# Ordering of the reused FFN activation buffer `g` between Vector SiLU and Pool quantization in a four-stage, pair-pipelined transformer kernel

A Trainium2 kernel in raw Bass, reviewed for correctness before it was run.

## The reference

~~~python
import numpy as np
import jax
import jax.numpy as jnp
def _softmax(x, axis=-1):
    return jax.nn.softmax(x, axis=axis)
def _gelu(x):
    return jax.nn.gelu(x, approximate=True)
def _silu(x):
    return jax.nn.silu(x)
def _sigmoid(x):
    return jax.nn.sigmoid(x)
def _layernorm(x, axis=-1, eps=1e-05):
    m = jnp.mean(x, axis=axis, keepdims=True)
    v = jnp.var(x, axis=axis, keepdims=True)
    return (x - m) / jnp.sqrt(v + eps)
def _scatter_add(tgt, idx, src, axis=0):
    return tgt.at[idx].add(src)
def _segment_sum(src, seg, n):
    return jax.ops.segment_sum(src, seg, n)
kernel_name = 'mk_early_fusion_d1_tok_img1024_r4_4797b3'
def setup_inputs(seed: int=0):
    np.random.seed(seed)
    _w = jnp.asarray
    def _rec_inputs():
        import jax
        import jax.numpy as jnp
        _rk = jax.random.key(seed)
        x = -0.00016672 + 0.999947 * jax.random.normal(jax.random.fold_in(_rk, 1), (16, 3, 96, 96), jnp.float32)
        txt = 0.00180885 + 1.15405 * jax.random.normal(jax.random.fold_in(_rk, 2), (16, 128, 256), jnp.float32)
        return (x, txt)
    x, txt = _rec_inputs()
    def _L0_tok_setup():
        import jax, jax.numpy as jnp
        import numpy as np
        B, C, H, W = (64, 3, 96, 96)
        P = 16
        HP, WP = (H // P, W // P)
        N = HP * WP
        F = C * P * P
        D = 256
        key = jax.random.key(seed)
        k1, k2, k3, k4, k5 = jax.random.split(key, 5)
        data = jax.random.normal(k1, (B, C, H, W), dtype=jnp.float32)
        lim = 1.0 / np.sqrt(F)
        W_lin = jax.random.uniform(k2, (D, F), minval=-lim, maxval=lim, dtype=jnp.float32)
        b_lin = jax.random.uniform(k3, (D,), minval=-lim, maxval=lim, dtype=jnp.float32)
        class_token = jax.random.normal(k4, (1, 1, D), dtype=jnp.float32)
        position_embeddings = jax.random.normal(k5, (1, N + 1, D), dtype=jnp.float32)
        return {'data': data, 'W_lin': W_lin, 'b_lin': b_lin, 'class_token': class_token, 'position_embeddings': position_embeddings}
    _L0_tok_all = _L0_tok_setup()
    _L0_tok_in = {k: v for k, v in _L0_tok_all.items() if k in ('W_lin', 'b_lin', 'class_token', 'position_embeddings')}
    del _L0_tok_all
    def _L0_attn_setup():
        import jax, jax.numpy as jnp
        import numpy as np
        import math
        B, S, D = (2, 512, 256)
        HQ, HKV = (16, 4)
        HD = D // HQ
        N_REP = HQ // HKV
        WINDOW = 64
        ROPE_BASE = 10000.0
        def _rope(x):
            s, hd = (x.shape[1], x.shape[-1])
            inv_freq = 1.0 / ROPE_BASE ** (jnp.arange(0, hd, 2, dtype=jnp.float32) / hd)
            ang = jnp.arange(s, dtype=jnp.float32)[:, None] * inv_freq
            cos = jnp.cos(ang)[None, :, None, :].astype(x.dtype)
            sin = jnp.sin(ang)[None, :, None, :].astype(x.dtype)
            x1, x2 = (x[..., ::2], x[..., 1::2])
            out = jnp.stack([x1 * cos - x2 * sin, x1 * sin + x2 * cos], axis=-1)
            return out.reshape(x.shape)
        key = jax.random.key(seed)
        ks = jax.random.split(key, 5)
        sc = 0.02
        return {'x': jax.random.normal(ks[0], (B, S, D), dtype=jnp.float32), 'Wq': jax.random.normal(ks[1], (D, HQ * HD), dtype=jnp.float32) * sc, 'Wk': jax.random.normal(ks[2], (D, HKV * HD), dtype=jnp.float32) * sc, 'Wv': jax.random.normal(ks[3], (D, HKV * HD), dtype=jnp.float32) * sc, 'Wo': jax.random.normal(ks[4], (HQ * HD, D), dtype=jnp.float32) * sc}
    _L0_attn_all = _L0_attn_setup()
    _L0_attn_in = {k: v for k, v in _L0_attn_all.items() if k in ('Wq', 'Wk', 'Wv', 'Wo')}
    del _L0_attn_all
    def _L0_ffn_setup():
        import jax, jax.numpy as jnp
        import numpy as np
        B, S, D_MODEL, D_HIDDEN = (4, 512, 256, 1024)
        def act_quant(x):
            scale = 127.0 / jnp.clip(jnp.max(jnp.abs(x), axis=-1, keepdims=True), 1e-05)
            return jnp.clip(jnp.round(x * scale), -128, 127) / scale
        def weight_quant(w):
            scale = 1.0 / jnp.clip(jnp.mean(jnp.abs(w)), 1e-05)
            return jnp.clip(jnp.round(w * scale), -1, 1) / scale
        def bit_linear(x, w):
            xq = x + jax.lax.stop_gradient(act_quant(x) - x)
            wq = w + jax.lax.stop_gradient(weight_quant(w) - w)
            return jnp.einsum('bsd,hd->bsh', xq, wq)
        def depthwise_conv1d(x_bcl, w, b):
            y = jax.lax.conv_general_dilated(x_bcl, w, window_strides=(1,), padding=[(1, 1)], dimension_numbers=('NCH', 'OIH', 'NCH'), feature_group_count=x_bcl.shape[1])
            return y + b[None, :, None]
        key = jax.random.key(seed)
        ks = jax.random.split(key, 5)
        lim1 = 1.0 / np.sqrt(D_MODEL)
        lim2 = 1.0 / np.sqrt(D_HIDDEN)
        limc = 1.0 / np.sqrt(3.0)
        return {'x': jax.random.normal(ks[0], (B, S, D_MODEL), dtype=jnp.float32), 'w1': jax.random.uniform(ks[1], (D_HIDDEN, D_MODEL), jnp.float32, -lim1, lim1), 'conv_w': jax.random.uniform(ks[2], (D_HIDDEN, 1, 3), jnp.float32, -limc, limc), 'conv_b': jax.random.uniform(ks[3], (D_HIDDEN,), jnp.float32, -limc, limc), 'w2': jax.random.uniform(ks[4], (D_MODEL, D_HIDDEN), jnp.float32, -lim2, lim2)}
    _L0_ffn_all = _L0_ffn_setup()
    _L0_ffn_in = {k: v for k, v in _L0_ffn_all.items() if k in ('w1', 'conv_w', 'conv_b', 'w2')}
    del _L0_ffn_all
    return {'x': x, 'txt': txt, 'L0_tok_W_lin': _L0_tok_in['W_lin'], 'L0_tok_b_lin': _L0_tok_in['b_lin'], 'L0_tok_class_token': _L0_tok_in['class_token'], 'L0_tok_position_embeddings': _L0_tok_in['position_embeddings'], 'L0_attn_Wq': _L0_attn_in['Wq'], 'L0_attn_Wk': _L0_attn_in['Wk'], 'L0_attn_Wv': _L0_attn_in['Wv'], 'L0_attn_Wo': _L0_attn_in['Wo'], 'L0_ffn_w1': _L0_ffn_in['w1'], 'L0_ffn_conv_w': _L0_ffn_in['conv_w'], 'L0_ffn_conv_b': _L0_ffn_in['conv_b'], 'L0_ffn_w2': _L0_ffn_in['w2']}
def reference(x, txt, L0_tok_W_lin, L0_tok_b_lin, L0_tok_class_token, L0_tok_position_embeddings, L0_attn_Wq, L0_attn_Wk, L0_attn_Wv, L0_attn_Wo, L0_ffn_w1, L0_ffn_conv_w, L0_ffn_conv_b, L0_ffn_w2):
    import jax
    import jax.numpy as jnp
    def _L0_tok_ref(data, W_lin, b_lin, class_token, position_embeddings):
        import jax, jax.numpy as jnp
        import numpy as np
        B, C, H, W = (64, 3, 96, 96)
        P = 16
        HP, WP = (H // P, W // P)
        N = HP * WP
        F = C * P * P
        D = 256
        b = data.shape[0]
        x = data.reshape(b, C, HP, P, WP, P)
        x = x.transpose(0, 2, 4, 1, 3, 5).reshape(b, N, F)
        x = jnp.einsum('bnf,df->bnd', x, W_lin) + b_lin
        cls = jnp.broadcast_to(class_token, (b, 1, D))
        out = jnp.concatenate([cls, x], axis=1) + position_embeddings
        return out
    def _L0_attn_ref(x, Wq, Wk, Wv, Wo):
        import jax, jax.numpy as jnp
        import numpy as np
        import math
        B, S, D = (2, 512, 256)
        HQ, HKV = (16, 4)
        HD = D // HQ
        N_REP = HQ // HKV
        WINDOW = 64
        ROPE_BASE = 10000.0
        def _rope(x):
            s, hd = (x.shape[1], x.shape[-1])
            inv_freq = 1.0 / ROPE_BASE ** (jnp.arange(0, hd, 2, dtype=jnp.float32) / hd)
            ang = jnp.arange(s, dtype=jnp.float32)[:, None] * inv_freq
            cos = jnp.cos(ang)[None, :, None, :].astype(x.dtype)
            sin = jnp.sin(ang)[None, :, None, :].astype(x.dtype)
            x1, x2 = (x[..., ::2], x[..., 1::2])
            out = jnp.stack([x1 * cos - x2 * sin, x1 * sin + x2 * cos], axis=-1)
            return out.reshape(x.shape)
        b, s, _ = x.shape
        xq = (x @ Wq).reshape(b, s, HQ, HD)
        xk = (x @ Wk).reshape(b, s, HKV, HD)
        xv = (x @ Wv).reshape(b, s, HKV, HD)
        xq = _rope(xq)
        xk = _rope(xk)
        keys = jnp.repeat(xk, N_REP, axis=2)
        values = jnp.repeat(xv, N_REP, axis=2)
        scores = jnp.einsum('bqhd,bkhd->bhqk', xq, keys) / math.sqrt(HD)
        idx = jnp.arange(s)
        mask = jnp.abs(idx[:, None] - idx[None, :]) <= WINDOW // 2
        scores = jnp.where(mask[None, None], scores, -jnp.inf)
        attn = jax.nn.softmax(scores.astype(jnp.float32), axis=-1).astype(xq.dtype)
        ctx = jnp.einsum('bhqk,bkhd->bqhd', attn, values).reshape(b, s, HQ * HD)
        return ctx @ Wo
    def _L0_ffn_ref(x, w1, conv_w, conv_b, w2):
        import jax, jax.numpy as jnp
        import numpy as np
        B, S, D_MODEL, D_HIDDEN = (4, 512, 256, 1024)
        def act_quant(x):
            scale = 127.0 / jnp.clip(jnp.max(jnp.abs(x), axis=-1, keepdims=True), 1e-05)
            return jnp.clip(jnp.round(x * scale), -128, 127) / scale
        def weight_quant(w):
            scale = 1.0 / jnp.clip(jnp.mean(jnp.abs(w)), 1e-05)
            return jnp.clip(jnp.round(w * scale), -1, 1) / scale
        def bit_linear(x, w):
            xq = x + jax.lax.stop_gradient(act_quant(x) - x)
            wq = w + jax.lax.stop_gradient(weight_quant(w) - w)
            return jnp.einsum('bsd,hd->bsh', xq, wq)
        def depthwise_conv1d(x_bcl, w, b):
            y = jax.lax.conv_general_dilated(x_bcl, w, window_strides=(1,), padding=[(1, 1)], dimension_numbers=('NCH', 'OIH', 'NCH'), feature_group_count=x_bcl.shape[1])
            return y + b[None, :, None]
        h = bit_linear(x, w1)
        h = depthwise_conv1d(h.transpose(0, 2, 1), conv_w, conv_b)
        h = h.transpose(0, 2, 1)
        h = jax.nn.silu(h)
        return bit_linear(h, w2)
    h = _L0_tok_ref(x, L0_tok_W_lin, L0_tok_b_lin, L0_tok_class_token, L0_tok_position_embeddings)
    h = jnp.concatenate([h, txt], axis=1)
    h = h + _L0_attn_ref(_layernorm(h, axis=-1), L0_attn_Wq, L0_attn_Wk, L0_attn_Wv, L0_attn_Wo)
    h = h + _L0_ffn_ref(_layernorm(h, axis=-1), L0_ffn_w1, L0_ffn_conv_w, L0_ffn_conv_b, L0_ffn_w2)
    return h
_drawn_inputs = setup_inputs
def setup_inputs(seed=0):
    import zlib
    import numpy as np
    out = dict(_drawn_inputs(seed))
    spreads = {}
    factors = {'L0_tok_b_lin': 6.412,
     'L0_attn_Wq': 8.0,
     'L0_attn_Wk': 8.0,
     'L0_attn_Wv': 4.575,
     'L0_attn_Wo': 4.749}
    for name, (base, spread) in spreads.items():
        noise = np.random.default_rng([zlib.crc32(name.encode()), seed]).standard_normal(out[name].shape)
        drawn = base * np.exp(spread * noise) if base else spread * noise
        out[name] = jnp.asarray(drawn.astype(out[name].dtype))
    for name, factor in factors.items():
        out[name] = (out[name] * factor).astype(out[name].dtype)
    return out
~~~

## The kernel before

This version failed with a data race:

~~~text
RaceCondition: Single-core race (core 0)
WRITE(shared) without proper synchronization with prior op READ(shared) which is Pool instruction #333, but this WRITE is only synchronized with Pool instructions through #332.
Prior Instruction I-594 :  PL TensorScalarPtr wait:S[gq_made1]>=7 out=[dt.float32@shared_set+5160:[[9224, 110], [1, 1024]]] in=[dt.float32@shared_set+4136:[[9224, 110], [1, 1024]], dt.float32@am2_set+8:[[15, 110], [1, 1]], 12582912] op0=AluOpType.mult reverse0=False op1=AluOpType.add reverse1=False apply_transpose=False is_tensor_scalar_addr=False is_scalar_tensor_tensor=False is_tensor_tensor_scan=False negate_second_output=False  update:S[g_rounded2]++1
Current Instruction I-2076 : DVE TensorScalarPtr wait:S[tanhed]>=57 out=[dt.float32@shared_set+2088:[[9224, 110], [1024, 3], [1, 128]]] in=[dt.float32@shared_set+1320:[[9224, 110], [1, 384]], 1, dt.float32@bank6_set:[[512, 110], [1, 384]]] op0=AluOpType.add reverse0=False op1=AluOpType.mult reverse1=False apply_transpose=False is_tensor_scalar_addr=False is_scalar_tensor_tensor=True is_tensor_tensor_scan=False negate_second_output=False  update:S[silued]++1
~~~

Parts that the change does not touch are left out, as marked.

~~~python
import numpy as np
from contextlib import ExitStack
import concourse.bass as bass
from concourse import mybir
F32 = mybir.dt.float32
BF16 = mybir.dt.bfloat16
F32R = mybir.dt.float32r
U16 = mybir.dt.uint16
ALU = mybir.AluOpType
ACT = mybir.ActivationFunctionType
AX = mybir.AxisListType
B = 16
CH, IMG, PATCH = 3, 96, 16
GRID = IMG // PATCH
NPATCH = GRID * GRID
TXT = 128
SEQ = 1 + NPATCH + TXT
D = 256
HQ, HKV, HD = 16, 4, 16
REP = HQ // HKV
HALF_WINDOW = 32
HID = 1024
LN_EPS = 1e-5
QMAX = 127.0
CLIP_MIN = 1e-5
PAIRS = B // 2
T = 2 * SEQ
NT = 3
TT = T // NT
KD = D // 128
MH = HID // 128
QB = 30
NB = T // QB
QP = REP * QB
KW = QB + 2 * HALF_WINDOW
SLOTS = 4
GROUPS = [range(g, min(g + SLOTS, NB)) for g in range(0, NB, SLOTS)]
VSTRIDE = 2 * HD
QK = HKV * HD
QGROUPS = REP + 1
KROWS = 2 * CH * PATCH
HALFP = PATCH // 2
NTOK = B * NPATCH
TOKT = -(-NTOK // 128)
LAST_TOK = NTOK - 128 * (TOKT - 1)
MAGIC = 12582912.0
NEG = -1e30
def key_start(j):
    return min(max(QB * j - HALF_WINDOW, 0), T - KW)
C_ID = 0
C_SEL = C_ID + 128
C_ROPE = C_SEL + HKV
C_KVM = C_ROPE + NT * 2 * HD
C_ONE = C_KVM + HKV
C_END = C_ONE + 128
STEP = 12
EMBED, NORM1 = 0, 1
TURN_XN, PROJECT_QK, ROPE = 2, 3, 3
TURN_Q = (5, 6, 8, 9, 10, 10)
PROJECT_V = (9, 11)
V_SPLIT = 8
SCORES = 11
TURN_P, CONTEXT = SCORES + 1, SCORES + 2
CTX_END = [CONTEXT + js[-1] for js in GROUPS]
PICK = [t + 1 for t in CTX_END]
TURN_INV = [t + 1 for t in PICK]
PROJECT_OUT = TURN_INV[-1] + 1
NORM2 = PROJECT_OUT + NT
TURN_XQ = NORM2 + 2
UP = TURN_XQ + 1
TURN_Y, SILU = UP + 2, UP + 3
SCALES2 = SILU + MH
DOWN = SCALES2 + 1
class Counts:
    def __init__(self, eng, n, loads=1):
        self.eng, self.n, self.per_load, self.known, self.older = eng, n, 16 * loads, {}, None
    def value(self, factor, less=0):
        if isinstance(self.n, int):
            return self.n * factor - less
        if (factor, less) not in self.known:
            if less:
                self.known[factor, less] = self.eng.snap(self.value(factor) - less)
# ... lines 83 to 98 left out
def in_flight(eng, pairs, loads=1):
    ages = [None if n is None else Counts(eng, n, loads) for n in pairs]
    for young, old in zip(ages, ages[1:]):
        if young is not None:
            young.older = old
    return ages
def due(ages, slot, start, count=1):
    times = [(n, slot + STEP * age - start) for age, n in enumerate(ages) if n is not None]
    return [(n, k) for n, k in times if 0 <= k < count]
def run_pairs(eng, step, loads=1):
# ... lines 109 to 141 left out
def build(nc, x, txt, w_lin, b_lin, cls, pos, wq, wk, wv, wo, w1, conv_w, conv_b, w2, consts, maskbits, out):
    with ExitStack() as ctx:
        def sb(name, shape, dt=F32):
            return ctx.enter_context(nc.sbuf_tensor(name, shape, dt))
        def sem(name):
            return ctx.enter_context(nc.semaphore(name))
        def sems(name, n):
            return [sem(f"{name}{k}") for k in range(n)]
        tok_dram = nc.dram_tensor("tok_scratch", (NTOK, D), F32, kind="Internal").ap()
# ... lines 151 to 242 left out
        banks = [ctx.enter_context(nc.psum_tensor(f"bank{k}", [128, 512], F32)) for k in range(8)]
        S_BANK, PT_BANK, C_BANK, N_BANK, F_BANK, Z_BANK, YT_BANK, G_BANK = banks
        LAST_Q = 2 * NT - 1
# ... lines 246 to 265 left out
        NG = len(GROUPS)
# ... lines 267 to 276 left out
        max2, clip2, inv2, scale2 = sem("max2"), sem("clip2"), sem("inv2"), sem("scale2")
        g_rounded, gq_made = sems("g_rounded", NT), sems("gq_made", NT)
        gqT_turned, gqT_kept, down_done = sems("gqT_turned", NT), sems("gqT_kept", NT), sems("down_done", NT)
        ffn_added, undo2 = sems("ffn_added", NT), sem("undo2")
        stored = sem("stored")
        LOADS_PER_PAIR = 6
        WEIGHT_LOADS = KD * REP + 4
# ... lines 284 to 295 left out
        def _(sp):
# ... lines 297 to 330 left out
            def step(ages, nxt):
                young, att, ffn, leaving = (ages + [None] * 3)[:4]
                if nxt is not None:
                    sp.wait_ge(embedded, young.pair)
                    load(nxt)
                if att is not None:
                    if ffn is not None:
                        sp.wait_ge(h1_made[NT - 1], ffn.pair)
                    sp.wait_ge(h0_young_in, att.dma)
                    sp.dma_start(h0[:, :, :], h0_young[:, :, :]).then_inc(h0_in, 16)
                if young is not None:
                    sp.wait_ge(embedded, young.pair)
                    if att is not None:
                        sp.wait_ge(h0_in, att.dma)
                    sp.dma_start(h0_young[:, :, :], emb[:, :, :]).then_inc(h0_young_in, 16)
                if ffn is not None:
                    sp.wait_ge(h1_made[NT - 1], ffn.pair)
                    if leaving is not None:
                        sp.wait_ge(ffn_added[NT - 1], leaving.pair)
                    sp.dma_start(h1_old[:, :, :], h1[:, :, :]).then_inc(h1_old_in, 16)
                if leaving is not None:
                    sp.wait_ge(ffn_added[NT - 1], leaving.pair)
                    sp.dma_start(out_v[leaving.pair - 1], osb[:, :, :]).then_inc(stored, 16)
# ... lines 354 to 361 left out
        def _(pool):
# ... lines 363 to 387 left out
            def embed(n):
                pool.wait_ge(hin_loaded, n.loads)
                if n.older is not None:
                    pool.wait_ge(h0_young_in, n.older.dma)
                nc.gpsimd.tensor_tensor(emb[:, :, :], hin[:, :, :], base[:, :, :], ALU.add).then_inc(embedded, 1)
            def rstd(n, var, ve, rs, done):
# ... lines 394 to 427 left out
            def quant_g(n, t):
# ... lines 429 to 431 left out
                nc.gpsimd.tensor_scalar(gr, g[:, t, :], am2[:, 2, t:t + 1], MAGIC,
                                        ALU.mult, ALU.add).then_inc(g_rounded[t], 1)
                wait_apart(pool, g_rounded[t], n.pair)
                nc.gpsimd.tensor_scalar(gq[:, t, :], gr, -MAGIC, 1.0,
                                        ALU.add, ALU.mult).then_inc(gq_made[t], 1)
# ... lines 437 to 455 left out
                            spread_inv(n, k)
                    for n, t in due(ages, s, SCALES2, NT):
                        quant_g(n, t)
                    for n, t in due(ages, s, ROPE, NT):
                        rope(n, t)
            run_pairs(pool, step, LOADS_PER_PAIR)
        @block.scalar
        def _(act):
            for s in range(4):
                act.wait_ge(wl_turned, s + 1)
                dt, px = s // 2, 4 * (s % 2)
                nc.scalar.copy(wlT[:, px:px + 4, dt * 128:(dt + 1) * 128],
                               banks[s][0:KROWS, :].rearrange("p (x d) -> p x d", x=4)).then_inc(wl_kept, 1)
            for s in range(4):
                act.wait_ge(w_turned, s + 1)
                src = banks[4 + s][:, :].bitcast(BF16)
                if s < 2:
                    dst = w1T[:, s, :]
                else:
                    t = s - 2
                    dst = w2T[:, :, t * 128:(t + 1) * 128]
                    src = src.rearrange("p (m d) -> p m d", m=MH)
                nc.scalar.copy(dst, src).then_inc(w_kept, 1)
            act.wait_ge(wts_in, 16 * WEIGHT_LOADS)
            act.wait_ge(zeroed, 3)
            def keep_xnT(n, k):
                act.wait_ge(xnT_turned[k], n.pair)
                nc.scalar.copy(xnT[:, k, :], F_BANK[:, 0:T]).then_inc(xnT_kept[k], 1)
            def keep_qk(n, t):
                act.wait_ge(qk_done[t], n.pair)
                nc.scalar.copy(qk[:, t, :], F_BANK[0:TT, 0:QGROUPS * QK]).then_inc(qk_kept[t], 1)
            def keep_v(n, part):
                j0, j1 = ((0, V_SPLIT), (V_SPLIT, NB))[part]
                act.wait_ge(v_done[part], n.pair)
                nc.scalar.copy(vw[:, j0:j1, :, 0:HD],
                               F_BANK[0:KW, 0:(j1 - j0) * QK].rearrange("p (j k h) -> p j k h", k=HKV, h=HD)
                               ).then_inc(v_kept[part], 1)
            def keep_q(n, load):
                t, dst = load // 2, (q_hl, q_lh)[load % 2]
                act.wait_ge(qT_turned[load], n.pair)
                nc.scalar.copy(dst[:, t * TT:(t + 1) * TT, :].bitcast(F32R),
                               (S_BANK if load == LAST_Q else F_BANK)[:, 0:REP * TT].rearrange("p (r c) -> p c r", r=REP)
                               ).then_inc(qT_kept[load], 1)
            def keep_k(n):
                act.wait_ge(kT_turned, n.pair)
                for kv in range(HKV):
                    o = nc.scalar.activation(kbd[:, kv, :].bitcast(F32R), F_BANK[:, 0:T], ACT.Copy,
                                             scale=kvmask[:, kv:kv + 1])
                o.then_inc(kbd_kept, 1)
            def keep_mid(n):
                act.wait_ge(sT_done, n.pair)
                nc.scalar.copy(sT[:, :], YT_BANK[:, 0:T]).then_inc(sT_kept, 1)
                act.wait_ge(xqT_turned, n.pair)
                nc.scalar.copy(xqT[:, :, :],
                               Z_BANK[:, :].bitcast(BF16)[:, 0:KD * T].rearrange("p (k c) -> p k c", k=KD)
                               ).then_inc(xqT_kept, 1)
            def mid(n, m):
                act.wait_ge(dequanted, n.tile(m))
                nc.scalar.activation(u[:, m % 4, :].rearrange("p (b s) -> p b s", b=2), hp[:, m % 4, :, 1:SEQ + 1],
                                     ACT.Identity, bias=cb[:, m:m + 1], scale=cw[:, m, 1:2]).then_inc(mid_tap, 1)
            def tanh(n, m):
                act.wait_ge(y_turned, n.tile(m))
                if m >= 2:
                    act.wait_ge(silued, n.tile(m - 2))
                nc.scalar.activation(th[:, m % 2, :], YT_BANK[0:TT, 0:NT * 128], ACT.Tanh,
                                     scale=0.5).then_inc(tanhed, 1)
            def exp(n, j):
                act.wait_ge(shifted, n.block(j))
                if j >= 3:
                    act.wait_ge(p_turned, n.block(j - 3))
                nc.scalar.activation(pr[:, j % 3, :], sm[:, j % 3, :], ACT.Exp,
                                     scale=HD ** -0.5).then_inc(exped, 1)
            def keep_pT(n, j):
                act.wait_ge(p_turned, n.block(j))
                nc.scalar.copy(pT[:, j % 3, :], PT_BANK[0:KW, 0:HKV * QP]).then_inc(pT_kept, 1)
            def keep_ctx(n, k):
                js = GROUPS[k]
                act.wait_ge(ctx_done[k], n.pair)
                nc.scalar.copy(ctxT[:, js[0] * QB:(js[-1] + 1) * QB, :],
                               C_BANK[:, 0:len(js) * QP].rearrange("p (q r) -> p q r", r=REP)).then_inc(ctx_kept[k], 1)
            def keep_gqT(n, t):
                act.wait_ge(gqT_turned[t], n.pair)
                if t == 2:
                    act.wait_ge(down_done[0], n.pair)
                nc.scalar.copy(gqT[:, t % 2, :], G_BANK[:, :].bitcast(BF16)[:, 0:MH * TT]).then_inc(gqT_kept[t], 1)
            def step(ages):
                for s in range(STEP):
                    for n, j in due(ages, s, SCORES + 1, NB):
                        exp(n, j)
                    for n, m in due(ages, s, TURN_Y, MH):
                        tanh(n, m)
                    for n, _ in due(ages, s, TURN_XN):
                        keep_xnT(n, 0)
                    for n, t in due(ages, s, PROJECT_QK, 2):
                        keep_qk(n, 2 * t)
                    for load in range(2 * NT - 1):
                        for n, _ in due(ages, s, TURN_Q[load]):
                            keep_q(n, load)
                    for n, t in due(ages, s, DOWN, NT):
                        keep_gqT(n, t)
                    for n, m in due(ages, s, UP, MH):
                        mid(n, m)
                    for n, j in due(ages, s, TURN_P, NB):
                        keep_pT(n, j)
                    for n, _ in due(ages, s, TURN_XN):
                        keep_xnT(n, 1)
                    for n, _ in due(ages, s, PROJECT_QK):
                        keep_qk(n, 1)
                    for n, _ in due(ages, s, TURN_Q[-1]):
                        keep_q(n, 2 * NT - 1)
                        keep_k(n)
                    for part in range(2):
                        for n, _ in due(ages, s, PROJECT_V[part]):
                            keep_v(n, part)
                    for n, _ in due(ages, s, TURN_XQ):
                        keep_mid(n)
                    for k in range(NG):
                        for n, _ in due(ages, s, CTX_END[k]):
                            keep_ctx(n, k)
            run_pairs(act, step)
        @block.vector
        def _(dve):
            link_count = [0]
            def link(o):
                link_count[0] += 1
                o.then_inc(setup_chain, 1)
                dve.wait_ge(setup_chain, link_count[0])
            dve.wait_ge(consts_in, 16)
            nc.vector.tensor_copy(identb[:, :], ident).then_inc(identb_made, 1)
            dve.wait_ge(w12_in, 32)
            nc.vector.tensor_reduce(wabs[:, 0:1], w1n[:, :, :], axis=AX.XY, op=ALU.add, apply_absolute_value=True)
            nc.vector.tensor_reduce(wabs[:, 1:2], w2n[:, :, :], axis=AX.XY, op=ALU.add,
                                    apply_absolute_value=True).then_inc(w_absed, 1)
            dve.wait_ge(w_sumall, 1)
            link(nc.vector.tensor_scalar(wstat[:, 0:2], banks[7][:, 0:2], 1.0 / (HID * D), CLIP_MIN,
                                         ALU.mult, ALU.max))
            nc.vector.tensor_scalar(w1s[:, :], wstat[:, 0:1], 1.0 / QMAX, None, ALU.mult)
            nc.vector.tensor_scalar(w2s[:, :], wstat[:, 1:2], 0.5 / QMAX, None, ALU.mult)
            link(nc.vector.reciprocal(wstat[:, 2:4], wstat[:, 0:2]))
            for n, (w, q) in enumerate(((w1n, w1q), (w2n, w2q))):
                link(nc.vector.tensor_scalar(w[:, :, :], w[:, :, :], wstat[:, 2 + n:3 + n], MAGIC, ALU.mult, ALU.add))
                link(nc.vector.tensor_scalar(w[:, :, :], w[:, :, :], MAGIC, 1.0, ALU.subtract, ALU.min))
                nc.vector.tensor_scalar(q[:, :, :], w[:, :, :], -1.0, None, ALU.max).then_inc(w_ternary, 1)
            dve.wait_ge(cls_in, 16 * 5)
            for s in range(TOKT):
                rows = 128 if s < TOKT - 1 else LAST_TOK
                dve.wait_ge(tok_summed, s + 1)
                nc.vector.tensor_tensor(tokp[0:rows, s, :], banks[s % 4][0:rows, 0:D], blin[0:rows, :],
                                        ALU.add).then_inc(tok_kept, 1)
            dve.wait_ge(zeroed, 3)
            def stats_of(n, h, st, mv, ve, stats, aggr, var):
                for t in range(NT):
                    o = nc.vector.bn_stats(st[:, t, :], h[:, t, :])
                o.then_inc(stats, 1)
                wait_apart(dve, stats, n.pair)
                for t in range(NT):
                    o = nc.vector.bn_aggr(mv[:, t, :], st[:, t, :])
                o.then_inc(aggr, 1)
                dve.wait_ge(aggr, n.pair)
                nc.vector.tensor_scalar(ve[:, :], mv[:, :, 1], LN_EPS, None, ALU.add).then_inc(var, 1)
            def norm1(n):
                dve.wait_ge(rstd1, n.pair)
                for t in range(NT):
                    o = nc.vector.tensor_scalar(xn[:, t, :], emb[:, t, :], mv1[:, t, 0:1], rs1[:, t:t + 1],
                                                ALU.subtract, ALU.mult)
                o.then_inc(xn_made, 1)
            def norm2(n):
                dve.wait_ge(rstd2, n.pair)
                for t in range(NT):
                    o = nc.vector.tensor_scalar(xn2[:, t, :], h1[:, t, :], mv2[:, t, 0:1], rs2[:, t:t + 1],
                                                ALU.subtract, ALU.mult)
                o.then_inc(xn2_made, 1)
                dve.wait_ge(xn2_made, n.pair)
                nc.vector.tensor_reduce(am1[:, 0, :], xn2[:, :, :], axis=AX.X, op=ALU.max,
                                        apply_absolute_value=True).then_inc(max1, 1)
                dve.wait_ge(max1, n.pair)
                nc.vector.tensor_scalar(am1[:, 1, :], am1[:, 0, :], CLIP_MIN, None, ALU.max).then_inc(clip1, 1)
                dve.wait_ge(clip1, n.pair)
                nc.vector.reciprocal(am1[:, 3, :], am1[:, 1, :]).then_inc(inv1, 1)
                dve.wait_ge(inv1, n.pair)
                nc.vector.tensor_scalar(am1[:, 2, :], am1[:, 3, :], QMAX, None, ALU.mult).then_inc(scale1, 1)
                for t in range(NT):
                    o = nc.vector.tensor_scalar(diag[:, t * TT:(t + 1) * TT], ident[0:TT, 0:TT], am1[:, 1, t:t + 1],
                                                w1s[0:TT, 0:1], ALU.mult, ALU.mult)
                o.then_inc(diag_made, 1)
            def dequant(n, m):
                dve.wait_ge(up_done, n.tile(m))
                if m == 0:
                    dve.wait_ge(sT_kept, n.pair)
                nc.vector.tensor_tensor(hp[:, m % 4, :, 1:SEQ + 1],
                                        Z_BANK[:, 0:T].rearrange("p (b s) -> p b s", b=2),
                                        sT[:, :].rearrange("p (b s) -> p b s", b=2), ALU.mult).then_inc(dequanted, 1)
            def tap(n, m, side, after, done):
                dve.wait_ge(after, n.tile(m))
                u_v = u[:, m % 4, :].rearrange("p (b s) -> p b s", b=2)
                nc.vector.scalar_tensor_tensor(out=u_v, in0=hp[:, m % 4, :, side:side + SEQ],
                                               scalar=cw[:, m, side:side + 1], in1=u_v,
                                               op0=ALU.mult, op1=ALU.add).then_inc(done, 1)
            def silu(n, m):
                dve.wait_ge(tanhed, n.tile(m))
                nc.vector.scalar_tensor_tensor(out=g[:, :, m * 128:(m + 1) * 128],
                                               in0=th[:, m % 2, :].rearrange("p (t c) -> p t c", t=NT), scalar=1.0,
                                               in1=YT_BANK[0:TT, 0:NT * 128].rearrange("p (t c) -> p t c", t=NT),
                                               op0=ALU.add, op1=ALU.mult).then_inc(silued, 1)
            def scales2(n):
                dve.wait_ge(silued, n.tile(MH - 1))
                nc.vector.tensor_reduce(am2[:, 0, :], g[:, :, :], axis=AX.X, op=ALU.max,
                                        apply_absolute_value=True).then_inc(max2, 1)
                dve.wait_ge(max2, n.pair)
                nc.vector.tensor_scalar(am2[:, 1, :], am2[:, 0, :], 2 * CLIP_MIN, None, ALU.max).then_inc(clip2, 1)
                dve.wait_ge(clip2, n.pair)
                nc.vector.reciprocal(am2[:, 3, :], am2[:, 1, :]).then_inc(inv2, 1)
                dve.wait_ge(inv2, n.pair)
                nc.vector.tensor_scalar(am2[:, 2, :], am2[:, 3, :], QMAX, None, ALU.mult).then_inc(scale2, 1)
                nc.vector.tensor_scalar(am2[:, 4, :], am2[:, 1, :], w2s[0:TT, 0:1], None, ALU.mult).then_inc(undo2, 1)
            def row_max(n, j):
                dve.wait_ge(scored, n.block(j))
                nc.vector.tensor_reduce(mx[:, j % 4, :],
                                        S_BANK[0:QP, 0:HKV * KW].rearrange("p (k c) -> p k c", k=HKV),
                                        axis=AX.X, op=ALU.max).then_inc(maxed, 1)
            def shift(n, j):
                dve.wait_ge(maxed, n.block(j))
                if j >= 3:
                    dve.wait_ge(exped, n.block(j - 3))
                nc.vector.tensor_tensor(sm[:, j % 3, :].rearrange("p (k c) -> p k c", k=HKV),
                                        S_BANK[0:QP, 0:HKV * KW].rearrange("p (k c) -> p k c", k=HKV),
                                        mx[:, j % 4, :].unsqueeze(2).to_broadcast([QP, HKV, KW]),
                                        ALU.subtract).then_inc(shifted, 1)
            def invert_sums(n, k):
                cnt = len(GROUPS[k]) * HKV
                dve.wait_ge(sums_picked[k], n.pair)
                nc.vector.reciprocal(rcp[:, k % 2, 0:cnt], N_BANK[0:QP, 0:cnt]).then_inc(sums_inv[k], 1)
            def norm_ctx(n, k):
                js = GROUPS[k]
                span = slice(js[0] * QB, (js[-1] + 1) * QB)
                dve.wait_ge(inv_turned[k], n.pair)
                nc.vector.tensor_tensor(ctxn[:, span, :], ctxT[:, span, :],
                                        N_BANK[:, 0:len(js) * QP].rearrange("p (c r) -> p c r", r=REP),
                                        ALU.mult).then_inc(ctx_normed[k], 1)
            def stats1_of(n):
                dve.wait_ge(embedded, n.pair)
                stats_of(n, emb, st1, mv1, ve1, stats1, aggr1, var1)
            def stats2_of(n):
                for t in range(NT):
                    dve.wait_ge(h1_made[t], n.pair)
                stats_of(n, h1, st2, mv2, ve2, stats2, aggr2, var2)
            def add_att(n, t):
                dve.wait_ge(wo_done[t], n.pair)
                if t == 0:
                    dve.wait_ge(h0_in, n.dma)
                    if n.older is not None:
                        dve.wait_ge(h1_old_in, n.older.dma)
                nc.vector.tensor_tensor(h1[:, t, :], N_BANK[0:TT, 0:D], h0[:, t, :],
                                        ALU.add).then_inc(h1_made[t], 1)
            def add_ffn(n, t):
                dve.wait_ge(down_done[t], n.pair)
                if t == 0:
                    dve.wait_ge(undo2, n.pair)
                    dve.wait_ge(h1_old_in, n.dma)
                    dve.wait_ge(stored, n.dma)
                o = nc.vector.scalar_tensor_tensor(out=osb[:, t, :], in0=G_BANK[0:TT, 0:D], scalar=am2[:, 4, t:t + 1],
                                                   in1=h1_old[:, t, :], op0=ALU.mult, op1=ALU.add)
                o.then_inc(ffn_added[t], 1)
            def step(ages):
                for s in range(STEP):
                    for n, m in due(ages, s, SILU, MH):
                        silu(n, m)
                    for n, j in due(ages, s, SCORES, NB):
                        row_max(n, j)
                    for n, m in due(ages, s, UP, MH):
                        dequant(n, m)
                    for n, j in due(ages, s, SCORES, NB):
                        shift(n, j)
                    for n, _ in due(ages, s, EMBED):
                        stats1_of(n)
                    for n, _ in due(ages, s, NORM1):
                        norm1(n)
                    for n, _ in due(ages, s, NORM2):
                        stats2_of(n)
                    for n, m in due(ages, s, UP + 1, MH):
                        tap(n, m, 0, mid_tap, left_tap)
                    for n, m in due(ages, s, UP + 1, MH):
                        tap(n, m, 2, left_tap, conv_done)
                    for n, _ in due(ages, s, NORM2):
                        norm2(n)
                    for n, t in due(ages, s, DOWN + 1, NT):
                        add_ffn(n, t)
                    for n, t in due(ages, s, PROJECT_OUT, NT):
                        add_att(n, t)
                    for n, _ in due(ages, s, SCALES2):
                        scales2(n)
                    for k in range(NG):
                        for n, _ in due(ages, s, PICK[k]):
                            invert_sums(n, k)
                        for n, _ in due(ages, s, TURN_INV[k]):
                            norm_ctx(n, k)
            run_pairs(dve, step)
        @block.tensor
        def _(pe):
            pe.wait_ge(consts_in, 16)
            pe.wait_ge(wlin_in, 16)
            for s in range(4):
                dt, px0 = s // 2, 4 * (s % 2)
                for n in range(4):
                    o = nc.tensor.transpose(banks[s][0:KROWS, n * 128:(n + 1) * 128], wlin[:, dt, px0 + n::HALFP], ident)
                o.then_inc(wl_turned, 1)
            pe.wait_ge(w_absed, 1)
            nc.tensor.matmul(banks[7][:, 0:2], ones, wabs[:, :], start=True, stop=True).then_inc(w_sumall, 1)
            pe.wait_ge(wl_kept, 4)
            pe.wait_ge(img_in, 16 * 2 * CH * GRID)
            for s in range(TOKT):
                rows = 128 if s < TOKT - 1 else LAST_TOK
                if s >= 4:
                    pe.wait_ge(tok_kept, s - 3)
                for px in range(HALFP):
                    at = HALFP + px + s * 128 * PATCH
                    o = nc.tensor.matmul(banks[s % 4][0:rows, 0:D],
                                         img[:, at:at + PATCH * (rows - 1) + 1:PATCH],
                                         wlT[:, px, :], start=(px == 0), stop=(px == HALFP - 1))
                o.then_inc(tok_summed, 1)
            pe.wait_ge(identb_made, 1)
            for s in range(4):
                pe.wait_ge(w_ternary, 1 if s < 2 else 2)
                dst = banks[4 + s][:, :].bitcast(BF16)
                for m in range(MH):
                    src = w1q[:, m, s * 128:(s + 1) * 128] if s < 2 else w2q[:, s - 2, m * 128:(m + 1) * 128]
                    o = nc.tensor.transpose(dst[:, m * 128:(m + 1) * 128], src, identb[:, :])
                o.then_inc(w_turned, 1)
            pe.wait_ge(w_kept, 4)
            pe.wait_ge(tok_kept, TOKT)
            pe.wait_ge(wts_in, 16 * WEIGHT_LOADS)
            pe.wait_ge(wo_in, 16 * HKV)
            pe.wait_ge(maskbits_in, 16)
            pe.wait_ge(zeroed, 3)
            def turn_xn(n, k):
                if k == 0:
                    pe.wait_ge(xn_made, n.pair)
                    if n.older is not None:
                        pe.wait_ge(v_kept[1], n.older.pair)
                else:
                    pe.wait_ge(xnT_kept[k - 1], n.pair)
                for t in range(NT):
                    o = nc.tensor.transpose(F_BANK[:, t * TT:(t + 1) * TT],
                                            xn[:, t, k * 128:(k + 1) * 128], ident[0:TT, 0:TT])
                o.then_inc(xnT_turned[k], 1)
            def project_qk(n, t):
                pe.wait_ge(xnT_kept[KD - 1] if t == 0 else qk_kept[t - 1], n.pair)
                for k in range(KD):
                    o = nc.tensor.matmul(F_BANK[0:TT, 0:QGROUPS * QK], xnT[:, k, t * TT:(t + 1) * TT],
                                         wqk[:, k, :], start=(k == 0), stop=(k == KD - 1))
                o.then_inc(qk_done[t], 1)
            def project_v(n, part):
                j0, j1 = ((0, V_SPLIT), (V_SPLIT, NB))[part]
                pe.wait_ge(kbd_kept if part else qT_kept[3], n.pair)
                for j in range(j0, j1):
                    k0 = key_start(j)
                    for k in range(KD):
                        o = nc.tensor.matmul(F_BANK[0:KW, (j - j0) * QK:(j - j0 + 1) * QK],
                                             xnT[:, k, k0:k0 + KW], wv_sb[:, k, :],
                                             start=(k == 0), stop=(k == KD - 1))
                o.then_inc(v_done[part], 1)
            def turn_q(n, load):
                t, part = load // 2, load % 2
                if part == 0:
                    pe.wait_ge(q_split[t], n.pair)
                if load == LAST_Q:
                    if n.older is not None:
                        pe.wait_ge(shifted, n.older.block(NB - 1))
                else:
                    last_user = {0: qk_kept[NT - 1], 4: v_kept[0]}
                    pe.wait_ge(last_user.get(load, qT_kept[load - 1]), n.pair)
                for r in range(REP):
                    o = nc.tensor.transpose((S_BANK if load == LAST_Q else F_BANK)[:, r * TT:(r + 1) * TT],
                                            qsp[:, t, r, part:part + 2, :].rearrange("p a c -> p (a c)"),
                                            ident[0:TT, 0:TT])
                o.then_inc(qT_turned[load], 1)
            def turn_k(n):
                pe.wait_ge(qT_kept[LAST_Q - 1], n.pair)
                for t in range(NT):
                    o = nc.tensor.transpose(F_BANK[:, t * TT:(t + 1) * TT],
                                            qsp[:, t, REP, 0:2, :].rearrange("p a c -> p (a c)"), ident[0:TT, 0:TT])
                o.then_inc(kT_turned, 1)
            def spread_scale(n):
                pe.wait_ge(diag_made, n.pair)
                if n.older is not None:
                    pe.wait_ge(silued, n.older.tile(MH - 1))
                nc.tensor.matmul(YT_BANK[:, 0:T], ones[0:TT, :], diag[:, :], start=True, stop=True).then_inc(sT_done, 1)
            def turn_xq(n):
                pe.wait_ge(xq_made, n.pair)
                dst = Z_BANK[:, :].bitcast(BF16)
                for k in range(KD):
                    for t in range(NT):
                        o = nc.tensor.transpose(dst[:, k * T + t * TT:k * T + (t + 1) * TT],
                                                xq[:, t, k * 128:(k + 1) * 128], identb[0:TT, 0:TT])
                o.then_inc(xqT_turned, 1)
            def up(n, m):
                if m == 0:
                    pe.wait_ge(xqT_kept, n.pair)
                else:
                    pe.wait_ge(dequanted, n.tile(m - 1))
                for k in range(KD):
# ... lines 857 to 859 left out
            def turn_y(n, m):
                pe.wait_ge(conv_done, n.tile(m))
                if m == 0:
                    pe.wait_ge(sT_kept, n.pair)
                else:
                    pe.wait_ge(silued, n.tile(m - 1))
# ... lines 866 to 905 left out
            def pick_row_sums(n, k):
                pe.wait_ge(ctx_kept[k], n.pair)
                if k:
                    pe.wait_ge(ctx_normed[k - 1], n.pair)
                elif n.older is not None:
                    pe.wait_ge(h1_made[NT - 1], n.older.pair)
                for c, j in enumerate(GROUPS[k]):
                    o = nc.tensor.matmul(N_BANK[0:QP, c * HKV:(c + 1) * HKV], ctxT[:, j * QB:(j + 1) * QB, :],
# ... lines 914 to 984 left out
_INS = ['x', 'txt', 'L0_tok_W_lin', 'L0_tok_b_lin', 'L0_tok_class_token', 'L0_tok_position_embeddings',
        'L0_attn_Wq', 'L0_attn_Wk', 'L0_attn_Wv', 'L0_attn_Wo', 'L0_ffn_w1', 'L0_ffn_conv_w', 'L0_ffn_conv_b',
        'L0_ffn_w2']
def kernel(**inputs):
# ... lines 989 to 995 left out
    for name, a in [(n, inputs[n]) for n in _INS] + [("consts", table), ("masks", masks)]:
        a = _np.ascontiguousarray(a)
        arrays[f"in_{name}"] = a
        args.append(nc.dram_tensor(f"in_{name}", a.shape, _mybir.dt.from_np(a.dtype), kind="ExternalInput").ap())
    out = nc.dram_tensor("out", (B, SEQ, D), F32, kind="ExternalOutput").ap()
# ... lines 1001 to 1004 left out
~~~

## The change

The kernel runs eight batch pairs through a software pipeline, with up to four pairs in flight and a new one started every 12 slots. The SiLU output `g` is a single buffer that Vector fills tile by tile and Pool then quantizes for the second bit-linear layer. The change makes the first SiLU tile of a pair wait until Pool has rounded the last third of the previous pair's `g`. The whole buffer is then free before any of it is rewritten.

~~~diff
--- before.py
+++ after.py
@@ -652,8 +652,10 @@
                                                scalar=cw[:, m, side:side + 1], in1=u_v,
                                                op0=ALU.mult, op1=ALU.add).then_inc(done, 1)
             def silu(n, m):
                 dve.wait_ge(tanhed, n.tile(m))
+                if m == 0 and n.older is not None:
+                    dve.wait_ge(g_rounded[NT - 1], n.older.pair)
                 nc.vector.scalar_tensor_tensor(out=g[:, :, m * 128:(m + 1) * 128],
                                                in0=th[:, m % 2, :].rearrange("p (t c) -> p t c", t=NT), scalar=1.0,
                                                in1=YT_BANK[0:TT, 0:NT * 128].rearrange("p (t c) -> p t c", t=NT),
                                                op0=ALU.add, op1=ALU.mult).then_inc(silued, 1)
~~~

## The check

The check is the build for the chip, then a run in the instruction-level simulator with its race detector on. The run must end, and the outputs must be finite and agree with the reference within bounds. The ways it can end:

A. it passes
B. a data race: two accesses to the same memory (SBUF, PSUM or DRAM) that nothing orders, a PSUM bank conflict among them
C. a semaphore race: a wait that different increments can meet, or an increment or clear that is not ordered with a wait and can change what the wait sees
D. deadlock or hang: instructions wait on each other for ever, whether the build finds the cycle, the simulator stops, or the run times out
E. NaN or inf turns up in an output or on the way
F. wrong values: finite, but they differ from the reference by more than the check allows
G. a read of memory that was never written or still holds another tile's data, or an access out of bounds
H. the build refuses the kernel: no space, an operand or instruction that the hardware rules do not allow, or a check of the builder such as low-precision accumulation
I. the chip stops the program with an error

## The review, before the run

**Schedule.** NB = 11, so the constants give PROJECT_OUT = 26, NORM2 = 29, UP = 32, TURN_Y = 34, SILU = 35, SCALES2 = 43 and DOWN = 44. With STEP = 12, `silu(n+1, 0)` falls at age 2, s = 11. The previous pair is then at age 3: `quant_g` at s = 7, 8, 9 and `add_ffn` at s = 9, 10, 11. Vector issues `silu` first in a slot, so `silu(n+1, 0)` precedes `add_ffn(n, 2)`.

**The reported race.** `add_ffn(n, 1)` waits `down_done[1]`, which carries order only through `quant_g(n, 1)`. That matches "through #332". The read of `g[:, 2, :]` is #333.
- While a younger pair exists, `norm_ctx(k=1)` at s = 10 probably supplies the missing order. In the drain that pair is absent, which explains why only pair 8 was caught (`tanhed>=57` is 7*8+1).

**The new wait.** `dve.wait_ge(g_rounded[NT - 1], n.older.pair)` waits for 7 when n = 8. #333 itself carries `update:S[g_rounded2]++1`, so the wait covers that read.
- t = 0 and t = 1: the Trainium skill's GPSIMD reference says consecutive Pool instructions are no barrier between cores. Here #333 waits `gq_made1>=7`, and t = 1's second operation follows its own `g_rounded` wait. The t = 0 link is in elided lines, but the old report already shows order through #332.
- Tiles m = 1..7 follow m = 0 in Vector order, so one wait per pair is enough.

**Is `older` right?** m = 0 is always at age 2, so `older` is the age-3 pair. It is None only for pair 1. In step 10 the pairs are 8 and 7, so the guard is active where the race was. `n.older.pair` is a value that Vector already uses for `scales2`.

**Semaphore.** Only Pool increments `g_rounded[2]`, once per pair. The eighth increment needs `scale2` of pair 8, which comes after this SiLU. No foreign increment can meet the wait. Several engines waiting on one semaphore is already normal here (`silued`).

**Deadlock.** Pool's `quant_g(n, 2)` at s = 9 needs `scale2` (Vector s = 7) and its own earlier work. Nothing visible makes Pool at s ≤ 9 need Vector at s = 11. Vector would wait for `down_done[2]`, a later event, in the same slot anyway.

**Drain after the old stopping point.** This is the least trusted place, because the earlier run never got past it and some waits are elided.
- `th`: `tanh` waits `silued` of m-2. For m = 0, PE's chain already passes `silued` of the older pair.
- YT_BANK: `turn_y(m)` waits `silued(m-1)`, and SiLU waits `tanhed`.
- Z_BANK: `up(m)` waits `dequanted(m-1)`.
- `u` and `hp`: the four-deep reuse is ordered through `up_done`, `dequanted` and `mid_tap`, with no younger pair needed.
- `am2`, `gr`, `gq`, `gqT`, G_BANK for pair 8: all are written in or after `scales2` of pair 8. Vector reaches that after `add_ffn(7, 2)`, hence after `down_done[2]` of pair 7.
- G_BANK inside a pair: `turn_gq` is elided. The per-third `ffn_added` semaphores suggest that PE waits on them, and pairs 1 to 6 ran through this code.
- `osb` and `h1_old`: `add_ffn` waits `stored` and `h1_old_in`. SP waits `ffn_added[NT - 1]` before overwriting `h1_old` or storing.

**Numerics.** `g` is 2·silu. `2 * CLIP_MIN` and `0.5 / QMAX` compensate. MAGIC rounding and the ternary clipping match the reference. Quantized integers are exact in bf16. The change alters no value. Values were never compared in the failed run, so a small risk remains.

**Build.** One more register-valued wait of a kind already used, with no new storage or operand.

Chances: A 82%, B 8%, C 1%, D 2%, E 1%, F 4%, G 1%, H 1%, I 0%.

Forecast: A

## The result

The version passed the check.

## Why

The old report names the conflict completely. Pool's rounding in `quant_g` read 1024 elements from `shared_set+4136`, and Vector wrote three runs of 128 from `shared_set+2088`, 1024 apart. The read starts 2048 elements after the write's base, so it is `g[:, 2, :]`, and the third run of the write begins exactly there. `tanhed>=57` is 7*8+1, which is the first SiLU tile of pair 8. `gq_made1>=7` makes the reader the t = 2 rounding of pair 7.

**What orders it now.** The new line is `dve.wait_ge(g_rounded[NT - 1], n.older.pair)`. The reading instruction itself carries `update:S[g_rounded2]++1`, so the seventh increment is that read's completion. Tiles 1 to 7 write later in Vector's own order, so one wait at m = 0 covers them.

**The other reads of `g`.**
- The second third: `gq_made[1]` comes from an operation behind `wait_apart(pool, g_rounded[t], n.pair)`, and the t = 2 rounding waits for it.
- The first third: part of its chain is left out. The old report already counted Vector as synchronized through #332, so only #333 was missing.
- `scales2` also reads `g`, on Vector itself, and `dve.wait_ge(max2, n.pair)` follows that read before any later SiLU.

**Which pair.** Slot 35 is age 2, s = 11. The older neighbour is at age 3, and its three roundings fall at s = 7, 8 and 9. The guard `n.older is not None` skips only pair 1, which has no earlier reader.

**No deadlock.** In Vector's order, `silu(n+1, 0)` comes before `add_ffn(n, 2)` in the same slot. The older pair's `scale2` was issued at s = 7, earlier still, so Pool's t = 2 rounding has its input without any later Vector instruction.

**Slips that would break it (not run).**
- `g_rounded[NT - 2]` would leave the t = 2 read unordered, the same race.
- `n.pair` in place of `n.older.pair` would hang. `silu(n, 0)` stands before `scales2(n)` in Vector's order. It would wait for Pool's t = 2 rounding of the same pair, which needs the `scale2` that Vector has not yet issued.
- A wait without the guard would fail on pair 1, whose `older` is None.

The two runs decide the main point. The only difference is the guarded wait, and the race is gone. Addresses and arithmetic are unchanged, and the outputs agree with the reference.

Not settled: why the detector named pair 8 and none before it. A younger pair's `norm_ctx` at s = 10 would supply the order for earlier pairs if it is fed through a PE `turn_inv` issued behind a wait on Pool's t = 2 work. That fits the counts, but the linking lines are left out. The runs also do not show how much time the wait costs.

## On a chip

The Trainium skill's GPSIMD reference says that the eight Pool cores are not held together by program order and that completion means all eight are done, so a wait on the reader's own increment is the form that should hold on silicon. The simulator pass leaves open what the extra wait costs in time. No chip run is shown.

## The review in hindsight

The forecast was right. The deciding step was tying the wait to the reading instruction: "#333 itself carries `update:S[g_rounded2]++1`, so the wait covers that read", together with the check that `older` is pair 7 when pair 8 writes. It also carried the trace past the old stopping point into the rest of the drain, where the earlier run gave no evidence.

There are two small flaws. The list of readers of `g` leaves out the reduction in `scales2`; it is safe through the `max2` wait, but the review never closed it. The account of why only pair 8 was caught says "probably" and then "which explains", although the link is in lines left out. That account bears on the old failure and not on whether the new wait is enough.

## What to carry to other kernels

When one buffer is refilled for the next trip, wait on a semaphore that the last read of the old contents increments itself, with the count of the trip that did the reading, and check that every other read of the old contents, on any engine, is ordered before the refill as well. Check the drain of a software pipeline separately, because order that comes by way of a younger trip's work would be missing there; the race above was reported on the last pair. Then check that the awaited increment does not depend on anything the waiting engine issues later.
